# A change to a kernel

A Trainium2 kernel in raw Bass. Each change is traced through the code before it is run; then its result is given, and at the end why.

## The inputs

From the reference program:

~~~python
kernel_name = 'mk_conv_preact_d4_conv_nchw16_02b452'
~~~

The reference program's inputs, by name, type and shape:

~~~text
x: float32 [4, 16, 512, 512]
L0_conv_blk1_w1: float32 [1, 3, 5, 5]
L0_conv_blk1_b1: float32 [1]
L0_conv_blk1_w2: float32 [1, 3, 5, 5]
L0_conv_blk1_b2: float32 [1]
L0_conv_blk1_w3: float32 [1, 3, 5, 5]
L0_conv_blk1_b3: float32 [1]
L0_conv_blk1_a: float32 []
L0_conv_blk1_b: float32 []
L0_conv_blk1_c: float32 []
L0_conv_blk2_w1: float32 [1, 3, 5, 5]
L0_conv_blk2_b1: float32 [1]
L0_conv_blk2_w2: float32 [1, 3, 5, 5]
L0_conv_blk2_b2: float32 [1]
L0_conv_blk2_w3: float32 [1, 3, 5, 5]
L0_conv_blk2_b3: float32 [1]
L0_conv_blk2_a: float32 []
L0_conv_blk2_b: float32 []
L0_conv_blk2_c: float32 []
L1_conv_weight_int8: float32 [16, 16, 3, 3]
L1_conv_scale_weight: float32 [16]
L1_conv_bias: float32 [16]
L3_conv_w_real: float32 [16, 16, 3, 3]
L3_conv_w_imag: float32 [16, 16, 3, 3]
L3_conv_b_real: float32 [16]
L3_conv_b_imag: float32 [16]
~~~

## The kernel

This version passes the check below. Parts that the changes do not touch are left out, as marked.

~~~python
from contextlib import ExitStack
from dataclasses import dataclass
import numpy as np
import concourse.bass as bass
from concourse import mybir
F32 = mybir.dt.float32
F16 = mybir.dt.float16
ALU = mybir.AluOpType
ACT = mybir.ActivationFunctionType
AX = mybir.AxisListType
NB, NC, NH, NW = 4, 16, 512, 512
PAD = 8
# ... lines 13 to 25 left out
def constants():
# ... lines 27 to 57 left out
        r, ch = p // 16, p % 16
# ... lines 59 to 105 left out
    hcs = np.zeros((128, 4, 32), np.float32)
    hcs[:, :, 0:3] = np.stack([np.ones((128, 4)), np.cos(th * h), np.sin(th * h)], 2)
    c["hcs"] = hcs
    sn = np.zeros(NW)
# ... lines 110 to 117 left out
        self.sem, self.n = sem, 0
# ... lines 119 to 122 left out
def dram(t, off, ap):
    return bass.AP(tensor=t.tensor, offset=t.offset + off, ap=ap)
def over(t, dims):
    return bass.AP(tensor=t.tensor, offset=t.offset, ap=[list(t.ap[0])] + dims)
# ... lines 127 to 129 left out
class Kernel:
    def __init__(self, nc, top, a, k, out):
        self.nc, self.top, self.a, self.k, self.out = nc, top, a, k, out
# ... lines 133 to 136 left out
        self.x2 = nc.dram_tensor("x2", (NB, 128, NC, 4, NW), F32).ap()
        self.x3 = nc.dram_tensor("x3", (NB, 128, NC, 4, NW), F32).ap()
        self.wtab = nc.dram_tensor("wtab", (64, 128, 1792), F16).ap()
        self.mom = nc.dram_tensor("mom", (NB, 4, 3, NC, NW), F32).ap()
        sb = self.sb
        self.ones = sb(top, "ones", [128, 128], F32)
# ... lines 143 to 145 left out
        self.wq = sb(top, "wq", [128, 2, 3, 128], F16)
        self.whq = sb(top, "whq", [128, 2, 2, 128], F16)
        self.swq = sb(top, "swq", [128, 2], F32)
        self.bf = sb(top, "bf", [128, NC], F32)
        self.gm = sb(top, "gm", [128, 6, 96], F32)
        self.vm = sb(top, "vm", [48, 2, 6, 48], F16)
        self.sv = sb(top, "sv", [128, 2], F32)
        self.blhs = sb(top, "blhs", [2, 128], F32)
# ... lines 154 to 161 stand in the diff
    def ps(self, ctx, name, shape, dt=F32):
        return ctx.enter_context(self.nc.psum_tensor(name, shape, dt))
    def sem(self, name):
        return self.top.enter_context(self.nc.semaphore(name))
# ... lines 166 to 168 left out
        self.sem = sem
# ... lines 170 to 172 left out
    def step(self, v, ins):
        self.tick(ins)
        v.wait_ge(self.sem, self.tick.n)
        return self.tick.n
# ... lines 177 to 205 left out
def spread_p(p, ch_sem, marks, K, mv, psum, n, s_pe):
    p.wait_ge(ch_sem, marks[0])
    p.matmul(psum[:, 0:n], K.ones[:, :], mv[:, :, 0], start=True, stop=True).then_inc(s_pe, 1)
    p.wait_ge(ch_sem, marks[1])
    p.matmul(psum[:, 0:n], K.ones[:, :], K.f_t[0][:, 0:n], start=True, stop=True).then_inc(s_pe, 1)
def own(v, ch, K, dst, tab, tmp):
    mine = K.pt[:, 8:16]
    each = bass.AP(tensor=mine.tensor, offset=mine.offset, ap=[list(mine.ap[0]), [0, NB], [1, 8]])
    tv = tmp[:, 0:32].rearrange("p (b g) -> p b g", g=8)
    ch.step(v, v.tensor_tensor(tv, tab[:, 0:32].rearrange("p (b g) -> p b g", g=8), each, ALU.mult))
    ch.step(v, v.tensor_reduce(dst, tv, AX.X, ALU.add))
def layer0(K):
    nc, a, k, top = K.nc, K.a, K.k, K.top
    sb, ps, sem = K.sb, K.ps, K.sem
    xs, ys, x, x1 = K.xs, K.ys, K.x, K.x1
    f_t, rstd, ones, pt = K.f_t, K.rstd, K.ones, K.pt
    cscale, cbias, wq, swq, gm, vm, sv, blhs = K.cscale, K.cbias, K.wq, K.swq, K.gm, K.vm, K.sv, K.blhs
    NU = NB * 16
    NG = 8 * NB
    with ExitStack() as ctx:
        xin = [sb(ctx, f"a_x{i}", [128, 2, 2048], F32) for i in range(2)]
# ... lines 227 to 247 left out
        st = sb(ctx, "c_st", [128, 8, 6], F32)
        win = [sb(ctx, "c_w0", [128, 16, RW], F16)]
        with ExitStack() as inner:
# ... lines 251 to 261 left out
            p1 = ps(inner, "p1", [128, 512])
            p3 = ps(inner, "p3", [128, 3, 2, 512])
        win.append(sb(ctx, "c_w1", [128, 16, RW], F16))
        pp = ps(ctx, "c_p", [128, 4, 512])
# ... lines 266 to 274 left out
        c_pe, c_act, c_hi, c_lo, c_pad, c_bn, c_mm, c_ag = (sem("c_" + n) for n in ("pe", "act", "hi", "lo", "pad", "bn", "mm", "ag"))
        w_c, w_f, w_t, w_sel, w_hi = (sem("w_" + n) for n in ("c", "f", "t", "sel", "hi"))
        w_td = [sem(f"w_td{i}") for i in range(2)]
        ch = Chain(a_v)
        mark = {}
        def place(u):
            blk, r = divmod(u, NU)
# ... lines 282 to 286 left out
        def rows(t, u, m, row, chan):
            blk, b, p, half = place(u)
# ... lines 289 to 299 left out
        def xwin(u):
            return xin[u % 2][:, 0, :].rearrange("p (g w) -> p g w", w=NW)
# ... lines 302 to 315 left out
        with nc.Block() as block:
            @block.vector
            def _(v):
# ... lines 319 to 348 left out
                def square():
                    v.wait_ge(w_p, 1)
                    ch.step(v, v.tensor_copy(cc[:, :, :].rearrange("p b d -> p (b d)"), p1[0:96, 0:18]))
                    sq_ = c2[0:27, 8:26].rearrange("p (b d) -> p b d", b=2)
# ... lines 353 to 454 left out
                def table(ht, z):
# ... lines 456 to 467 left out
                    v.tensor_tensor(mwh[z][:, 1], mw[z][:, 1], mwh[z][:, 0], ALU.subtract).then_inc(w_f, 1)
                def halves(u, g):
# ... lines 470 to 479 left out
                    v.scalar_tensor_tensor(lo, tl[:, :], YS, hi, ALU.mult, ALU.subtract).then_inc(c_lo, 1)
                def total(u, g):
                    blk, b, p, half = place(u)
                    n, xw, tl = 4 * u + g, xwin(u), tt_[(4 * u + g) % 3]
                    v.wait_ge(c_act, n + 1)
                    if g == 0:
                        v.wait_ge(c_xd[u % 2], 32 * ((u - NU) // 2 + 1))
                    v.tensor_tensor(xw[:, g, :], tl[:, :], xw[:, g, :], ALU.add).then_inc(c_lo, 1)
                    v.wait_ge(c_lo, n + 1)
# ... lines 489 to 500 stand in the diff
                ch.step(v, v.memset(ones[:, :], 1.0))
                ch.step(v, v.memset(we[:, :, :, :], 0.0))
# ... lines 503 to 513 left out
                for u in range(2 * NU):
                    blk, b, p, half = place(u)
                    for g in range(4):
# ... lines 517 to 523 left out
                        if (u, g) in ((2, 2), (3, 1)):
                            mark["v", u] = ch.n
# ... lines 526 to 533 stand in the diff
                    p.wait_ge(a_v, mark["m", i])
                    p.matmul(ap[:, 0:1], ones[:, :], am[:, :, 0], start=True, stop=True).then_inc(a_p, 1)
                def p1_(i):
                    p.wait_ge(a_v, mark["d", i])
                    p.matmul(ap[:, 1:2], ones[:, :], d0, start=True, stop=True).then_inc(a_p, 1)
                def products(u, g):
                    blk, b, pr, half = place(u)
# ... lines 541 to 598 left out
            def _(s):
# ... lines 600 to 606 left out
                def evict(u, g):
                    blk, b, _, half = place(u)
# ... lines 609 to 612 left out
                    s.activation(tt_[n % 3][:, :], pp[:, n % 4, :], ACT.Tanh,
                                 bias=cbias[:, blk:blk + 1], scale=cscale[:, blk:blk + 1]).then_inc(c_act, 1)
# ... lines 615 to 681 left out
            def _(e):
# ... lines 683 to 695 left out
                def load(u):
                    blk, b, p, half = place(u)
                    src = ys if blk else xs
                    if u >= 2:
                        e.wait_ge(c_pe, 4 * (u - 1))
                    elif u == 1:
                        e.wait_ge(a_v, mark["wc"])
                    if blk:
                        r = 16 * b + 2 * min(7, p + 1) + 2
                        e.wait_ge(c_yd[0], n_ys(r))
                        e.wait_ge(c_yd[1], n_ys(r + 1))
                    else:
                        e.wait_ge(a_sd, n_xs(8 * b + min(7, p + 1) + 1))
                    if u == 0:
                        for g, gp, h8 in ((g, gp, h8) for g in range(4) for gp in range(2) for h8 in range(2)):
                            e.dma_start(win[0][gp + 2 * h8:128:4, 4 * g:4 * g + 4].rearrange("p k w -> p (k w)"),
                                        dram(xs, pair(0, gp, 0, 4 * g) + h8 * (8 * VP - RW), [[CP, 16], [RW, 2], [1, 4 * RW]])).then_inc(c_l0[g // 2], 16)
                        return
                    for gp in (0, 1) if p == 0 else (p + 1,):
                        for h8 in range(2):
                            e.dma_start(win[half][gp % 2 + 2 * h8:128:4].rearrange("p k w -> p (k w)"),
                                        dram(src, pair(b, gp, 0, 16 * half) + h8 * (8 * VP - RW), [[CP, 16], [RW, 2], [1, 16 * RW]])).then_inc(c_ld[half], 16)
# ... lines 718 to 724 stand in the diff
                    for m in range(2):
                        e.dma_start(xwin(u)[m::2], rows(x, u, m, NW, NH * NW)).then_inc(c_xd[u % 2], 16)
                def store_y(u):
                    blk, b, p, half = place(u)
                    e.wait_ge(c_pad, 2 * (u + 1))
                    for j in (0, 2, 1, 3):
                        y = yt[u % 2][32 * j:32 * j + 32].rearrange("p r l w -> p r (l w)")
                        for m, gp, slot in [(0, p, 1), (1, p + 1, 0)] + [(1, 0, 0)] * (p == 0) + [(0, 8, 1)] * (p == 7):
                            e.dma_start(dram(ys, pair(b, gp, slot, 16 * half + j), [[VP, 16], [4 * RW, 4], [1, RW]]), y[m::2]).then_inc(c_yd[u % 2], 16)
                def store_x1(u):
                    e.wait_ge(c_lo, 4 * u + 4)
                    blk, b, p, half = place(u)
                    for m, z in ((m, z) for m in range(2) for z in range(2)):
                        e.dma_start(dram(x1[b], (2 * p + m) * 4 * NW + (2 * half + z) * NW, [[4 * NC * NW, 64], [64 * 4 * NC * NW, 2], [1, NW]]),
                                    xwin(u)[m::2, 2 * z:2 * z + 2]).then_inc(c_1d[u % 2], 16)
# ... lines 740 to 762 left out
                for u in range(2 * NU):
                    blk, b, p, half = place(u)
# ... lines 765 to 783 left out
                for q in range(2):
                    e.wait_ge(c_1d[q], 64 * (NU // 2))
                    e.wait_ge(w_td[q], 16 * 32)
def layer1(K, F):
# ... lines 788 to 795 stand in the diff
        id32 = sb(ctx, "d_id", [128, 128], F32)
        mx = sb(ctx, "d_mx", [128, 2, 32], F32)
        mxt = sb(ctx, "d_mxt", [64, 1], F32)
        mxd = sb(ctx, "d_mxd", [64, 64], F32)
        sm = sb(ctx, "d_sm", [128, 40], F32)
        qm = sb(ctx, "d_qm", [128, 4], F32)
        qr = sb(ctx, "d_qr", [128, 4], F32)
        qb = sb(ctx, "d_qb", [128, 4], F32)
# ... lines 804 to 811 stand in the diff
        sx = sb(ctx, "d_sx", [128, 4, NW], F32)
        sq_ = sb(ctx, "d_sq", [128, 4, NW + 2], F16)
        qs = sb(ctx, "d_qs", [128, 2, 4], F32)
# ... lines 815 to 823 stand in the diff
        mark = {}
        with nc.Block() as block:
            @block.vector
            def _(v):
# ... lines 828 to 834 stand in the diff
                    v.wait_ge(d_c, i + 1)
                    v.tensor_scalar(q, q, 127.0, -127.0, ALU.min, ALU.max).then_inc(d_q, 1)
                def measure(n):
                    i, j = divmod(n, 4)
                    b, g = divmod(i, 16)
                    s = st[b % 2]
                    v.wait_ge(d_x, n + 1)
                    if (g, j) == (0, 0) and b >= 2:
                        v.wait_ge(d_ag, b - 1)
                    v.bn_stats(s[:, 4 * g + j, :], xin[i % NXD][:, j, :]).then_inc(d_bn, 1)
# ... lines 845 to 865 stand in the diff
                ch.step(v, v.tensor_scalar(sm[:, 1:2], sm[:, 0:1], 1.0 / 128, None, ALU.mult))
                ch.step(v, v.reciprocal(sm[:, 2:3], sm[:, 1:2]))
                ch.step(v, v.tensor_scalar(rstd[:, 0:32], rstd[:, 0:32], sm[:, 2:3], None, ALU.mult))
                ch.step(v, v.tensor_tensor(sm[:, 3:4], swq[:, 0:1], sm[:, 1:2], ALU.mult))
                own(v, ch, K, qm[:, :], mean, tmp)
                own(v, ch, K, qr[:, :], rstd, tmp)
                ch.step(v, v.scalar_tensor_tensor(qb[:, :], qm[:, :], -1.0, qr[:, :], ALU.mult, ALU.mult))
                mark["ready"] = ch.n
# ... lines 874 to 886 stand in the diff
                    for n in range(4 * i, 4 * i + 4):
# ... lines 888 to 890 left out
                measure(NT - 1)
# ... lines 892 to 908 stand in the diff
            @block.tensor
            def _(p):
                def halo(i):
                    h = hq[i % 3]
                    p.wait_ge(d_hd[i % 3], 128 * (i // 3 + 1))
                    if i >= 2:
                        p.wait_ge(d_x, 4 * (i - 1))
                    for jj in range(2):
                        for dx in range(2):
                            for wl in range(2):
# ... lines 919 to 925 stand in the diff
                    for j in range(4):
# ... lines 927 to 942 stand in the diff
                    p.wait_ge(d_v, mark[m])
# ... lines 944 to 957 stand in the diff
                    if i >= NR:
                        s.wait_ge(d_c, i - NR + 1)
                    s.activation(tq[i % NR][:, :, :], xin[i % NXD][:, :, :], ACT.Identity, bias=qb[:, b:b + 1], scale=qr[:, b:b + 1]).then_inc(d_n, 1)
                def whole(i):
                    t = tq[i % NR][:, :, :]
                    s.wait_ge(d_n, i + 1)
                    s.activation(t, t, ACT.Identity, bias=up[:, 0:1]).then_inc(d_r, 1)
                def small(i):
                    s.wait_ge(d_r, i + 1)
                    if i >= NQ:
                        s.wait_ge(d_pe, 4 * (i - NQ + 1))
                        s.wait_ge(d_h, i - NQ + 2)
                    s.activation(qt[i % NQ][:, :, 1:NW + 1], tq[i % NR][:, :, :], ACT.Identity, bias=down[:, 0:1]).then_inc(d_c, 1)
# ... lines 971 to 977 stand in the diff
                    if 0 <= i + 1 < NI:
# ... lines 979 to 986 stand in the diff
                q.memset(sx[:, :, :], 0.0).then_inc(d_z, 1)
                q.memset(up[:, :], MAGIC).then_inc(d_z, 1)
                q.memset(down[:, :], -MAGIC).then_inc(d_z, 1)
# ... lines 990 to 995 stand in the diff
            def _(e):
                def item(t, i):
                    b, g = divmod(i, 16)
                    return dram(t[b], g * 512 * NW, [[4 * NW, 128], [1, 4 * NW]])
                def load(i):
                    if i >= NXD:
# ... lines 1002 to 1007 stand in the diff
                def load_seams():
                    e.wait_ge(d_z, 1)
                    for b in range(NB):
                        for s_, row, j in ((0, 127, 1), (1, 0, 0)):
                            e.dma_start(sx[32 * b + 16 * s_:32 * b + 16 * s_ + 16, j:j + 3, :].rearrange("p a w -> p (a w)"),
                                        dram(K.x1[b], (row * NC * 4 + s_) * NW, [[4 * NW, 16], [1, 3 * NW]])).then_inc(d_sl, 16)
                def halo(i):
                    b, g = divmod(i, 16)
                    if i >= 3:
                        e.wait_ge(d_h, i - 2)
                    else:
                        e.wait_ge(d_z, 8 + 2 * NQ)
                    if g == 0:
                        e.wait_ge(d_v, mark["seam_q"])
                    if g < 15:
                        e.wait_ge(d_q, i + 2)
                    else:
                        e.wait_ge(d_q, i + 1)
                    above = qt[(i - 1) % NQ][112:128] if g else sq_[32 * b:32 * b + 16]
                    below = qt[(i + 1) % NQ][0:16] if g < 15 else sq_[32 * b + 16:32 * b + 32]
                    for z in range(2):
                        for t in range(2):
                            for s_, src in enumerate((above, below)):
                                p0 = 64 * z + 32 * t + 16 * s_
                                e.dma_start(hq[i % 3][p0:p0 + 16].rearrange("p a w -> p (a w)")[:, 0:2 * (NW + 2) - t],
                                            src[:, 2 * z:2 * z + 2].rearrange("p a w -> p (a w)")[:, t:]).then_inc(d_hd[i % 3], 16)
                e.dma_start(id32[:, :], k["id32"]).then_inc(d_id, 16)
# ... lines 1035 to 1037 left out
                e.dma_start(F.cs[:, :, :, :], dram(k["cs"], 0, [[0, 128], [1, 1024]])).then_inc(F.sem, 16)
                e.dma_start(F.hil[:, :, :, :, :], k["hil"]).then_inc(F.sem, 16)
                e.dma_start(F.phi[:, :, :], k["phi"]).then_inc(F.sem, 16)
                e.dma_start(F.id16[:, :], k["id16"]).then_inc(F.sem, 16)
                e.dma_start(F.bmov[:, :], k["bmov"].rearrange("a b c -> a (b c)")).then_inc(F.sem, 16)
                for i in range(NI + 2):
                    if i < NI:
                        halo(i)
                    if i >= 2:
# ... lines 1047 to 1066 stand in the diff
        vl = [sb(ctx, f"e_vl{i}", [128, 2, 4, NW], F16) for i in range(2)]
        st = [sb(ctx, f"e_st{i}", [128, 4, 6], F32) for i in range(2)]
        mo = [sb(ctx, f"e_mo{i}", [128, NW], F32) for i in range(2)]
        mv3 = sb(ctx, "e_mv", [128, 64, 2], F32)
# ... lines 1071 to 1077 stand in the diff
        ch = Chain(e_v)
        mark = {}
        def cols(j):
            return max(0, 128 * j - 8), min(512, 128 * j + 136)
# ... lines 1082 to 1094 stand in the diff
                        v.scalar_tensor_tensor(xi[:, hb, :], po[:, n % 3, :], 1.0 / (17 * GS), xi[:, hb, :], ALU.mult, ALU.add).then_inc(e_x, 1)
                        for h_ in ([hb - 1] if hb else []) + ([3] if hb == 3 else []):
                            v.wait_ge(e_x, 4 * i + h_ + 1)
                            if h_ == 0 and i >= 2:
                                v.wait_ge(e_ag, i - 1)
                            v.bn_stats(s[:, h_, :], xi[:, h_, :]).then_inc(e_bn, 1)
                    v.wait_ge(e_bn, 4 * (i + 1))
                    v.bn_aggr(mv3[:, i, :], s[:, :, :].rearrange("p a b -> p (a b)")).then_inc(e_ag, 1)
                bias = over(K.bf[:, :], [[0, NB], [1, NC]])
                two = over(mean[:, :], [[1, 32], [0, 2]])
                v3, v2 = nb[:, :].rearrange("p (b c) -> p b c", c=NC), nb[:, :].rearrange("p (t c) -> p t c", c=2)
# ... lines 1106 to 1111 stand in the diff
                    if 1 <= z <= NI:
                        second(z - 1)
                v.wait_ge(e_ag, NI)
                m3 = mv3[:, :, 0].rearrange("p (b c) -> p b c", c=NC)
                ch.step(v, v.tensor_tensor(m3, m3, bias, ALU.add))
                mark["sum"] = spread_v(v, ch, K, mv3, pv[:, 0, :], 64, e_p, 0)
                mi, vi = mean[:, :].rearrange("p (g c) -> p g c", c=2), f_t[1][:, :].rearrange("p (g c) -> p g c", c=2)
# ... lines 1119 to 1127 left out
                mark["rt"] = root(v, ch, e_rt, 1, ve, sq, r0, t, f_t[0][:, 0:32], rstd[:, 0:32], EPS5)
                ch.step(v, v.tensor_scalar(rstd[:, 0:32], rstd[:, 0:32], GS, None, ALU.mult))
            @block.tensor
            def _(p):
                def first(i):
                    h = hl[i % 3]
# ... lines 1134 to 1140 stand in the diff
                            p.wait_ge(e_vl, 3 * (i - 1) + wb)
                        for hb in range(4):
                            c0, c1 = cols(hb)
                            for l in range(2):
                                t = p.matmul(pg[:, c0:c1], h[:, l, hb, 128 * wb:128 * wb + 128], band[:, c0 - 128 * hb + 8:c1 - 128 * hb + 8],
                                             start=(hb == 0 and l == 0), stop=(hb == 3 and l == 1), skip_group_check=True)
                        t.then_inc(e_pv, 1)
                def second(i):
# ... lines 1149 to 1151 left out
                    for hb in range(4):
                        n = 4 * i + hb
                        pg = po[:, n % 3, :]
                        if n >= 3:
                            p.wait_ge(e_x, n - 2)
                        for wb in range(4):
                            c0, c1 = cols(wb)
                            for l in range(2):
                                t = p.matmul(pg[:, c0:c1], v[:, l, wb, 128 * hb:128 * hb + 128], band[:, c0 - 128 * wb + 8:c1 - 128 * wb + 8],
                                             start=(wb == 0 and l == 0), stop=(wb == 3 and l == 1), skip_group_check=True)
                        t.then_inc(e_po, 1)
                def third(i):
                    p.wait_ge(e_x, 4 * i + 4)
# ... lines 1165 to 1171 stand in the diff
                    if z < NI:
                        first(z)
# ... lines 1174 to 1179 left out
                spread_p(p, e_v, mark["sum"], K, mv3, pv[:, 0, :], 64, e_p)
            @block.scalar
            def _(s):
# ... lines 1183 to 1197 stand in the diff
                        s.wait_ge(e_pv, n + 1)
                        if wb == 0 and i >= 2:
                            s.wait_ge(e_po, 4 * (i - 1))
                        s.activation(vl[i % 2][:, 0, wb, :], pv[:, wb, :], ACT.Copy, scale=1.0 / 17).then_inc(e_vh, 1)
                        if wb == 0:
                            if i >= 2:
                                s.wait_ge(e_v0l, i - 1)
                            s.activation(v0[i % 2][:, :], pv[:, 0, :], ACT.Copy, scale=1.0 / 17).then_inc(e_v0, 1)
                def third(i):
                    s.wait_ge(e_pm, i + 1)
                    if i >= 2:
# ... lines 1209 to 1215 stand in the diff
                        first(z)
                    if z + 2 < NI:
                        prepare(z + 2)
                    if z >= 2:
                        third(z - 2)
                root_step(s, e_v, mark["rt"], e_rt, f_t[2][:, 0:32], f_t[3][:, 0:32])
            @block.gpsimd
# ... lines 1223 to 1231 stand in the diff
                    q.tensor_tensor(vl[z % 2][:, 1, 0, :], v0[z % 2][:, :], vl[z % 2][:, 0, 0, :], ALU.subtract).then_inc(e_v0l, 1)
                    if z + 2 < NI:
                        prepare(z + 2)
            @block.sync
            def _(e):
                def plane(t, i):
# ... lines 1238 to 1266 stand in the diff
    nc, k, out = K.nc, K.k, K.out
    sb, ps, sem = K.sb, K.ps, K.sem
    f_t, rstd, mean, pt = K.f_t, K.rstd, K.mean, K.pt
    gm, vm, sv, blhs, x3, mom = K.gm, K.vm, K.sv, K.blhs, K.x3, K.mom
    cs, ci, hil, phi, id16, bmov = F.cs, F.ci, F.hil, F.phi, F.id16, F.bmov
    NXF, LAG = 20, 6
    NI = NB + 64 * NB
    passes = ((0, 0), (1, 0), (0, 1))
    with ExitStack() as ctx:
# ... lines 1276 to 1278 left out
        xin = [sb(ctx, f"f_x{i}", [128, NW], F32) for i in range(NXF)]
        gt = [sb(ctx, f"f_g{i}", [128, NW], F32) for i in range(3)]
        hl = [sb(ctx, f"f_hl{i}", [128, 2, NB, 2, 256], F16) for i in range(3)]
# ... lines 1282 to 1285 left out
        wq = [w[:, 384:768].rearrange("p (l f n) -> p l f n", l=2, f=3) for w in wt]
# ... lines 1287 to 1297 left out
        io = [sem(f"f_io{i}") for i in range(NXF)]
        sl = [sem(f"f_sl{b}") for b in range(NB)]
# ... lines 1300 to 1304 left out
        ch = Chain(f_v)
        mark = {}
# ... lines 1307 to 1323 left out
        with nc.Block() as block:
            @block.vector
            def _(v):
                def sums(i):
                    xi = part(i, 0)
# ... lines 1329 to 1333 left out
                def low(i):
                    n, h = item(i)[2], place(i)[0]
                    v.wait_ge(f_hi, i + 1)
                    v.tensor_tensor(h[0:n, 1, :, 0:256], par(gt[i % 3][0:n, :]), h[0:n, 0, :, 0:256], ALU.subtract).then_inc(f_lo, 1)
# ... lines 1338 to 1356 left out
                def finish(i):
                    b, ht, n, is_sum = item(i)
                    a0, a1, xi = y0[i % 3], t1[i % 3], xin[i % NXF]
# ... lines 1360 to 1381 left out
                mark["ready"] = ch.step(v, v.scalar_tensor_tensor(fm[:, :, :], fm[:, :, :], -1.0, fr[:, :, :], ALU.mult, ALU.mult))
# ... lines 1383 to 1400 left out
            def _(p):
                def turn(i):
                    n, h = item(i)[2], place(i)[0]
                    tv = tp[:, :].rearrange("p (z n) -> p z n", n=128)
# ... lines 1405 to 1517 left out
            def _(s):
                def normal(i):
# ... lines 1520 to 1527 left out
                    s.activation(gt[i % 3][0:n, :], source(i)[0:n, :], ACT.Identity,
                                 bias=fm[0:n, v, b:b + 1], scale=fr[0:n, v, b:b + 1]).then_inc(f_g, 1)
# ... lines 1530 to 1535 left out
                def turn(i):
                    n = item(i)[2]
                    tv = tp[:, :].rearrange("p (z n) -> p z n", n=128)
# ... lines 1539 to 1564 left out
                def mix(i):
# ... lines 1566 to 1569 left out
                    for z in range(2):
                        s.activation(y0[i % 3][0:n, z], P[0:n, 0, 256 * z:256 * z + 256], ACT.Identity,
                                     bias=k_[0:n, 6 + z:7 + z], scale=inv(i)).then_inc(f_y0, 1)
# ... lines 1573 to 1607 left out
            def _(e):
                def load(i):
                    b, ht, n, is_sum = item(i)
                    if is_sum:
                        if b >= 2:
                            e.wait_ge(f_g, b - 1)
                        for z in range(4):
                            e.dma_start(part(b, z)[0:48, :], dram(mom[b, z], 0, [[NW, 48], [1, NW]])).then_inc(sl[b], 16)
                        return
                    if i >= NB + NXF:
                        e.wait_ge(io[i % NXF], 32 * ((i - NB) // NXF))
                    elif i >= 12:
                        e.wait_ge(f_g, NB)
                    e.dma_start(xin[i % NXF][:, :], dram(x3[b], 512 * (ht % 16) * NW + ht // 16 * NW, [[4 * NW, 128], [1, NW]])).then_inc(io[i % NXF], 16)
# ... lines 1622 to 1647 left out
                for i in range(NXF):
                    e.wait_ge(io[i], 32 * len([r for r in range(NB, NI) if r % NXF == i]))
@dataclass
class Tables:
    sem: object
    cs: object
    ci: object
    hil: object
# ... lines 1656 to 1661 stand in the diff
        layer0(K)
        F = Tables(
            sem=K.sem("f_const"),
            cs=K.sb(top, "f_cs", [128, 2, 2, 256], F32),
            ci=K.sb(top, "f_ci", [128, 2, 2, 256], F32),
            hil=K.sb(top, "f_hil", [128, 2, 2, 2, 260], F16),
# ... lines 1668 to 1676 stand in the diff
    from concourse.bass_utils import run_bass_kernel_spmd
    nc = bacc.Bacc("TRN2", target_bir_lowering=False, num_devices=1)
# ... lines 1679 to 1690 left out
~~~

## The check

Each version is built for the chip and then run in the instruction-level simulator with its race detector on. The run must end, and the outputs must be finite and agree with the reference within bounds. A version can fail by a data race, a semaphore race, a deadlock, NaN or inf, wrong values, a read of memory that it has not written, or a refusal by the build. The simulator fills memory that was never written with NaN and refuses most reads of bytes that still belong to an earlier tile.

## Change 1, to the kernel above

~~~diff
--- before.py
+++ after.py
@@ -154,8 +154,8 @@
         self.mean = sb(top, "mean", [128, 64], F32)
         self.rstd = sb(top, "rstd", [128, 64], F32)
         self.f_t = [sb(top, f"f_t{i}", [128, 64], F32) for i in range(6)]
-        self.x1min = sb(top, "x1min", [128, 64], F32)
-        self.x1max = sb(top, "x1max", [128, 64], F32)
+        self.x1min = sb(top, "x1min", [128, 256], F32)
+        self.x1max = sb(top, "x1max", [128, 256], F32)
         self.mv1 = sb(top, "mv1", [128, 32, 2], F32)
     def sb(self, ctx, name, shape, dt):
         return ctx.enter_context(self.nc.sbuf_tensor(name, shape, dt))
@@ -489,12 +489,13 @@
                     if g == 0 and half == 0 and u > NU:
                         v.wait_ge(c_ag, (u - NU) // 2)
                     v.bn_stats(st[:, 4 * half + g, :], xw[:, g, :]).then_inc(c_bn, 1)
-                def extremes(u):
+                def extremes(u, g):
+                    c = 4 * (u - NU) + g
+                    v.tensor_reduce(K.x1max[:, c:c + 1], xwin(u)[:, g, :], AX.X, ALU.max).then_inc(c_mm, 1)
+                    v.tensor_reduce(K.x1min[:, c:c + 1], xwin(u)[:, g, :], AX.X, ALU.min).then_inc(c_mm, 1)
+                def gather(u):
                     blk, b, p, half = place(u)
                     r = u - NU
-                    flat = xwin(u).rearrange("p g w -> p (g w)")
-                    v.tensor_reduce(K.x1max[:, r:r + 1], flat, AX.X, ALU.max).then_inc(c_mm, 1)
-                    v.tensor_reduce(K.x1min[:, r:r + 1], flat, AX.X, ALU.min).then_inc(c_mm, 1)
                     if half == 1:
                         v.wait_ge(c_bn, 4 * (r + 1))
                         v.bn_aggr(K.mv1[:, r // 2, :], st[:, :, :].rearrange("p a b -> p (a b)")).then_inc(c_ag, 1)
@@ -526,8 +527,10 @@
                         if table_of(u) is not None and g % 2 == 0:
                             table(table_of(u), g // 2)
                         (total if blk else halves)(u, g)
+                        if blk:
+                            extremes(u, g)
                     if blk:
-                        extremes(u)
+                        gather(u)
             @block.tensor
             def _(p):
                 def p0(i):
@@ -718,7 +721,7 @@
                 def load_res(u):
                     r = u - NU
                     if r >= 2:
-                        e.wait_ge(c_mm, 2 * (r - 1))
+                        e.wait_ge(c_mm, 8 * (r - 1))
                         e.wait_ge(c_1d[u % 2], 64 * (r // 2))
                     else:
                         e.wait_ge(a_lo, NG - 1 + u % 2)
@@ -788,8 +791,8 @@
     nc, k = K.nc, K.k
     sb, ps, sem = K.sb, K.ps, K.sem
     f_t, rstd, mean, ones, pt = K.f_t, K.rstd, K.mean, K.ones, K.pt
-    swq, wq, whq = K.swq, K.wq, K.whq
-    NXD, NQ, NR, AHEAD = 10, 6, 3, 7
+    swq, wq, whq, xin, d_io = K.swq, K.wq, K.whq, F.ring, F.io
+    NXD, NQ, NR, AHEAD = len(F.ring), 6, 3, 7
     NI = NB * 16
     NT = 4 * NI
     with ExitStack() as ctx:
@@ -804,8 +807,7 @@
         up = sb(ctx, "d_up", [128, 1], F32)
         down = sb(ctx, "d_down", [128, 1], F32)
         pp = ps(ctx, "d_pp", [128, 8, 512])
-        p1 = pp[:, 0, :]
-        xin = [sb(ctx, f"d_x{i}", [128, 4, NW], F32) for i in range(NXD)]
+        p1, p2 = pp[:, 0, :], pp[:, 1, :]
         tq = [sb(ctx, f"d_t{i}", [128, 4, NW], F32) for i in range(NR)]
         qt = [sb(ctx, f"d_q{i}", [128, 4, NW + 2], F16) for i in range(NQ)]
         hq = [sb(ctx, f"d_h{i}", [128, 2, NW + 2], F16) for i in range(3)]
@@ -815,9 +817,8 @@
         qv = sb(ctx, "d_qv", [128, 2], F32)
         st = [sb(ctx, f"d_st{i}", [128, 64, 6], F32) for i in range(2)]
         mv = sb(ctx, "d_mv", [128, NB, 2], F32)
-        d_io = [sem(f"d_io{i}") for i in range(NXD)]
         d_hd = [sem(f"d_hd{i}") for i in range(3)]
-        d_sl, d_sn, d_sr, d_sc, d_z, d_c = (sem("d_" + n) for n in ("sl", "sn", "sr", "sc", "z", "c"))
+        d_sl, d_z, d_c, d_m = (sem("d_" + n) for n in ("sl", "z", "c", "m"))
         d_id, d_v, d_p, d_rt, d_n, d_r, d_q, d_h, d_pe, d_x, d_bn, d_ag = (
             sem("d_" + n) for n in ("idl", "v", "p", "rt", "n", "r", "q", "h", "pe", "x", "bn", "ag"))
         ch = Chain(d_v)
@@ -828,7 +829,10 @@
                 def close(n):
                     i, j = divmod(n, 4)
                     xj = xin[i % NXD][:, j, :]
-                    v.wait_ge(d_pe, n + 1)
+                    if i < 2:
+                        v.wait_ge(d_h, i + 1)
+                    else:
+                        v.wait_ge(d_pe, n + 1)
                     v.scalar_tensor_tensor(xj, pp[:, 4 * (i % 2) + j, :], sm[:, 3:4], xj, ALU.mult, ALU.add).then_inc(d_x, 1)
                 def clip(i):
                     q = qt[i % NQ][:, :, :].rearrange("p a w -> p (a w)")
@@ -845,21 +849,21 @@
                     if (g, j) == (15, 3):
                         v.wait_ge(d_bn, n + 1)
                         v.bn_aggr(mv[:, b, :], s[:, :, :].rearrange("p a b -> p (a b)")).then_inc(d_ag, 1)
+                for t_, (tab, op, sg) in enumerate(((K.x1max, ALU.max, 1.0), (K.x1min, ALU.min, -1.0))):
+                    tv = tab[:, :].rearrange("p (u h) -> p u h", h=8)
+                    ch.step(v, v.tensor_reduce(mx[:, t_, :], tv, AX.X, op))
+                    mark["mx"] = ch.step(v, v.tensor_scalar(mx[:, t_, :], mx[:, t_, :], sg, None, ALU.mult))
                 mark["sum1"] = spread_v(v, ch, K, K.mv1, p1, 32, d_p, 0)
+                v.wait_ge(d_id, 16)
+                v.wait_ge(d_m, 1)
+                ch.step(v, v.tensor_reduce(mxt[:, :], p2[0:64, 0:128], AX.X, ALU.max))
+                mark["mxd"] = ch.step(v, v.tensor_scalar(mxd[:, :], id32[0:64, 0:64], mxt[:, 0:1], None, ALU.mult))
                 ve, sq, r0, t = (z[:, 0:32] for z in f_t[2:6])
                 mark["rt1"] = root(v, ch, d_rt, 1, ve, sq, r0, t, f_t[1][:, 0:32], rstd[:, 0:32], EPS5)
-                for t_, (tab, op, sg) in enumerate(((K.x1max, ALU.max, 1.0), (K.x1min, ALU.min, -1.0))):
-                    tv = tab[:, :].rearrange("p (u h) -> p u h", h=2)
-                    ch.step(v, v.tensor_reduce(mx[:, t_, :], tv, AX.X, op))
-                    mark["mx"] = ch.step(v, v.tensor_scalar(mx[:, t_, :], mx[:, t_, :], sg, None, ALU.mult))
-                v.wait_ge(d_id, 16)
-                v.wait_ge(d_p, 3)
-                ch.step(v, v.tensor_reduce(mxt[:, :], p1[0:64, 0:128], AX.X, ALU.max))
-                mark["mxd"] = ch.step(v, v.tensor_scalar(mxd[:, :], id32[0:64, 0:64], mxt[:, 0:1], None, ALU.mult))
                 tmp, big = f_t[0], f_t[1]
-                v.wait_ge(d_p, 4)
-                ch.step(v, v.tensor_tensor(big[:, 0:32], p1[:, 0:32], mean[:, 0:32], ALU.subtract))
-                ch.step(v, v.tensor_tensor(big[:, 32:64], p1[:, 32:64], mean[:, 0:32], ALU.add))
+                v.wait_ge(d_m, 2)
+                ch.step(v, v.tensor_tensor(big[:, 0:32], p2[:, 0:32], mean[:, 0:32], ALU.subtract))
+                ch.step(v, v.tensor_tensor(big[:, 32:64], p2[:, 32:64], mean[:, 0:32], ALU.add))
                 for z in range(2):
                     ch.step(v, v.tensor_tensor(big[:, 32 * z:32 * z + 32], big[:, 32 * z:32 * z + 32], rstd[:, 0:32], ALU.mult))
                 ch.step(v, v.tensor_reduce(sm[:, 0:1], big[:, 0:64], AX.X, ALU.max))
@@ -874,13 +878,18 @@
                 for z, own_q in enumerate((qr, qb)):
                     ch.step(v, v.tensor_tensor(qs[:, z, :], own_q[:, :], pt[:, 46:50], ALU.mult))
                 mark["seam"] = ch.step(v, v.tensor_reduce(qv[:, :], qs[:, :, :], AX.X, ALU.add))
-                clip(0), clip(1)
-                v.wait_ge(d_sc, 1)
-                q = sq_[:, :, :].rearrange("p a w -> p (a w)")
-                ch.step(v, v.tensor_scalar(q, q, 127.0, -127.0, ALU.min, ALU.max))
+                v.wait_ge(d_sl, 128)
+                v.wait_ge(d_z, 3)
+                s4 = sx[:, :, :].rearrange("p a w -> p (a w)")
+                q4 = sq_[:, :, :].rearrange("p a w -> p (a w)")
+                ch.step(v, v.tensor_scalar(s4, s4, qv[:, 0:1], qv[:, 1:2], ALU.mult, ALU.add))
+                ch.step(v, v.tensor_scalar(s4, s4, up[:, 0:1], None, ALU.add))
+                ch.step(v, v.tensor_scalar(sq_[:, :, 1:NW + 1], sx[:, :, :], down[:, 0:1], None, ALU.add))
+                v.wait_ge(d_z, 5)
+                ch.step(v, v.tensor_scalar(q4, q4, 127.0, -127.0, ALU.min, ALU.max))
                 for j, s_ in ((0, 1), (3, 0)):
                     mark["seam_q"] = ch.step(v, v.tensor_scalar(sq_[:, j, :], sq_[:, j, :], pt[:, 44 + s_:45 + s_], None, ALU.mult))
-                clip(2)
+                clip(0), clip(1), clip(2)
                 for i in range(NI):
                     if i + 3 < NI:
                         clip(i + 3)
@@ -892,17 +901,16 @@
                 w8, rhs = pt[:, 16:24], f_t[0]
                 v.wait_ge(d_ag, NB)
                 ch.step(v, v.tensor_scalar(mv[:, :, 0], mv[:, :, 0], swq[:, 1:2], None, ALU.add))
-                for b in range(NB):
-                    mark["own1"] = ch.step(v, v.tensor_scalar(rhs[:, 8 * b:8 * b + 8], w8, mv[:, b, 0:1], None, ALU.mult))
-                v.wait_ge(d_p, 5)
+                each, r4 = over(w8, [[0, NB], [1, 8]]), rhs[:, 0:32].rearrange("p (b g) -> p b g", g=8)
+                mark["own1"] = ch.step(v, v.tensor_tensor(r4, over(mv[:, :, :], [[2, NB], [0, 8]]), each, ALU.mult))
+                v.wait_ge(d_p, 3)
                 ch.step(v, v.tensor_copy(mean[:, 0:32], p1[:, 0:32]))
                 own(v, ch, K, qm[:, :], mean, f_t[1])
                 ch.step(v, v.tensor_tensor(qm[:, :], mv[:, :, 0], qm[:, :], ALU.subtract))
                 ch.step(v, v.tensor_tensor(qm[:, :], qm[:, :], qm[:, :], ALU.mult))
                 ch.step(v, v.tensor_tensor(qm[:, :], qm[:, :], mv[:, :, 1], ALU.add))
-                for b in range(NB):
-                    mark["own2"] = ch.step(v, v.tensor_scalar(rhs[:, 8 * b:8 * b + 8], w8, qm[:, b:b + 1], None, ALU.mult))
-                v.wait_ge(d_p, 6)
+                mark["own2"] = ch.step(v, v.tensor_tensor(r4, over(qm[:, :], [[1, NB], [0, 8]]), each, ALU.mult))
+                v.wait_ge(d_p, 4)
                 ch.step(v, v.tensor_copy(f_t[1][:, 0:32], p1[:, 0:32]))
                 mark["rt2"] = root(v, ch, d_rt, 2, ve, sq, r0, t, f_t[1][:, 0:32], rstd[:, 0:32], EPS5)
                 ch.step(v, v.tensor_scalar(rstd[:, 0:32], rstd[:, 0:32], GS, None, ALU.mult))
@@ -919,7 +927,7 @@
                                 for z in range(2):
                                     q = slice(64 * z, 64 * z + 64)
                                     t = p.matmul(pp[:, 4 * (i % 2) + 2 * z + jj, :], whq[q, wl, dx, :], h[q, jj, 2 * dx:2 * dx + NW],
-                                                 start=(dx == 0 and wl == 0), stop=False, tile_position=(64 * z, 0))
+                                                 start=(i >= 2 and dx == 0 and wl == 0), stop=(i < 2 and dx == 1 and wl == 1), tile_position=(64 * z, 0))
                     t.then_inc(d_h, 1)
                 def tiles(i):
                     p.wait_ge(d_q, i + 1)
@@ -927,16 +935,18 @@
                         for dx in range(3):
                             for wl in range(2):
                                 t = p.matmul(pp[:, 4 * (i % 2) + j, :], wq[:, wl, dx, :], qt[i % NQ][:, j, dx:dx + NW],
-                                             start=False, stop=(dx == 2 and wl == 1))
+                                             start=(i < 2 and dx == 0 and wl == 0), stop=(i >= 2 and dx == 2 and wl == 1))
                         t.then_inc(d_pe, 1)
-                spread_p(p, d_v, mark["sum1"], K, K.mv1, p1, 32, d_p)
                 p.wait_ge(d_id, 16)
                 p.wait_ge(d_v, mark["mx"])
-                p.transpose(p1[0:64, 0:128], mx[:, :, :].rearrange("p a b -> p (a b)"), id32[:, :]).then_inc(d_p, 1)
+                p.transpose(p2[0:64, 0:128], mx[:, :, :].rearrange("p a b -> p (a b)"), id32[:, :]).then_inc(d_m, 1)
+                spread_p(p, d_v, mark["sum1"], K, K.mv1, p1, 32, d_p)
                 p.wait_ge(d_v, mark["mxd"])
-                p.matmul(p1[:, 0:64], ones[0:64, :], mxd[:, :], start=True, stop=True).then_inc(d_p, 1)
+                p.matmul(p2[:, 0:64], ones[0:64, :], mxd[:, :], start=True, stop=True).then_inc(d_m, 1)
                 p.wait_ge(d_v, mark["ready"])
-                for i in range(NI):
+                tiles(0), tiles(1)
+                halo(0), halo(1)
+                for i in range(2, NI):
                     halo(i)
                     tiles(i)
                 for m in ("own1", "own2"):
@@ -944,14 +954,6 @@
                     p.matmul(p1[:, 0:32], ones[:, :], f_t[0][:, 0:32], start=True, stop=True).then_inc(d_p, 1)
             @block.scalar
             def _(s):
-                def seam():
-                    s.wait_ge(d_sl, 128)
-                    s.wait_ge(d_v, mark["seam"])
-                    s.activation(sx[:, :, :], sx[:, :, :], ACT.Identity, bias=qv[:, 1:2], scale=qv[:, 0:1]).then_inc(d_sn, 1)
-                    s.wait_ge(d_sn, 1)
-                    s.activation(sx[:, :, :], sx[:, :, :], ACT.Identity, bias=up[:, 0:1]).then_inc(d_sr, 1)
-                    s.wait_ge(d_sr, 1)
-                    s.activation(sq_[:, :, 1:NW + 1], sx[:, :, :], ACT.Identity, bias=down[:, 0:1]).then_inc(d_sc, 1)
                 def scale_in(i):
                     b, g = divmod(i, 16)
                     s.wait_ge(d_io[i % NXD], 32 * (i // NXD) + 16)
@@ -971,7 +973,7 @@
                 ve, sq = (z[:, 0:32] for z in f_t[2:4])
                 root_step(s, d_v, mark["rt1"], d_rt, ve, sq)
                 s.wait_ge(d_v, mark["ready"])
-                s.wait_ge(d_z, 8 + 2 * NQ)
+                s.wait_ge(d_z, 5 + 2 * NQ)
                 for i in range(-2, NI):
                     if i + 2 < NI:
                         scale_in(i + 2)
@@ -979,8 +981,6 @@
                         whole(i + 1)
                     if i >= 0:
                         small(i)
-                    if i == 1:
-                        seam()
                 root_step(s, d_v, mark["rt2"], d_rt, ve, sq)
             @block.gpsimd
             def _(q):
@@ -990,6 +990,7 @@
                 for t in [sq_] + qt:
                     q.memset(t[:, :, 0:1], 0.0).then_inc(d_z, 1)
                     q.memset(t[:, :, NW + 1:NW + 2], 0.0).then_inc(d_z, 1)
+                q.wait_ge(d_v, mark["ready"])
                 for t in hq:
                     q.memset(t[:, :, :], 0.0).then_inc(d_z, 1)
             @block.sync
@@ -1002,6 +1003,12 @@
                         e.wait_ge(d_io[i % NXD], 32 * (i // NXD))
                         e.wait_ge(d_bn, 4 * (i - NXD + 1))
                     e.dma_start(xin[i % NXD][:, :, :].rearrange("p a w -> p (a w)"), item(K.x1, i)).then_inc(d_io[i % NXD], 16)
+                def load_plane(i):
+                    r = NI + i
+                    e.wait_ge(d_io[r % NXD], 32 * (r // NXD))
+                    e.wait_ge(d_bn, 4 * (r - NXD + 1))
+                    e.dma_start(xin[r % NXD][:, :, :].rearrange("p a w -> p (a w)"),
+                                dram(K.x2[0], 4 * i * NW, [[4 * NC * NW, 128], [1, 4 * NW]])).then_inc(d_io[r % NXD], 16)
                 def store(i):
                     e.wait_ge(d_x, 4 * (i + 1))
                     e.dma_start(item(K.x2, i), xin[i % NXD][:, :, :].rearrange("p a w -> p (a w)")).then_inc(d_io[i % NXD], 16)
@@ -1047,20 +1054,23 @@
                         store(i - 2)
                     if i + AHEAD < NI:
                         load(i + AHEAD)
+                    elif i < NI:
+                        load_plane(i + AHEAD - NI)
                 for i in range(NXD):
                     e.wait_ge(d_io[i], 32 * len([r for r in range(NI) if r % NXD == i]))
-def layer2(K):
+def layer2(K, F):
     nc, k = K.nc, K.k
     sb, ps, sem = K.sb, K.ps, K.sem
     f_t, rstd, mean = K.f_t, K.rstd, K.mean
     x2, x3, mom = K.x2, K.x3, K.mom
-    NXE = 8
+    xin, e_io = F.ring, F.io
+    NXE = len(xin)
     NI = NB * NC
+    R0, AHEAD = NB * 16, 7
     with ExitStack() as ctx:
         band = sb(ctx, "e_band", [128, 144], F16)
         hcs = sb(ctx, "e_hcs", [128, 4, 32], F32)
         nb = sb(ctx, "e_nb", [128, NI], F32)
-        xin = [sb(ctx, f"e_x{i}", [128, 4, NW], F32) for i in range(NXE)]
         gt = [sb(ctx, f"e_g{i}", [128, 4, NW], F32) for i in range(2)]
         hl = [sb(ctx, f"e_hl{i}", [128, 2, 4, NW], F16) for i in range(3)]
         v0 = [sb(ctx, f"e_v0{i}", [128, NW], F32) for i in range(2)]
@@ -1071,7 +1081,6 @@
         pv = ps(ctx, "e_pv", [128, 4, 512])
         po = ps(ctx, "e_po", [128, 3, 512])
         pm = ps(ctx, "e_pm", [128, 512])
-        e_io = [sem(f"e_io{i}") for i in range(NXE)]
         e_ms = [sem(f"e_ms{i}") for i in range(2)]
         e_c, e_v, e_p, e_rt, e_g, e_hi, e_lo, e_pv, e_vh, e_v0, e_v0l, e_vl, e_po, e_x, e_bn, e_ag, e_pm, e_mo = (
             sem("e_" + n) for n in ("c", "v", "p", "rt", "g", "hi", "lo", "pv", "vh", "v0", "v0l", "vl", "po", "x", "bn", "ag", "pm", "mo"))
@@ -1082,13 +1091,17 @@
         with nc.Block() as block:
             @block.vector
             def _(v):
+                def low():
+                    for hb in range(4):
+                        v.wait_ge(e_hi, hb + 1)
+                        v.tensor_tensor(hl[0][:, 1, hb], gt[0][:, hb], hl[0][:, 0, hb], ALU.subtract).then_inc(e_lo, 1)
                 def first(i):
                     for wb in range(1, 4):
                         n = 4 * i + wb
                         v.wait_ge(e_vh, n + 1)
                         v.scalar_tensor_tensor(vl[i % 2][:, 1, wb, :], pv[:, wb, :], 1.0 / 17, vl[i % 2][:, 0, wb, :], ALU.mult, ALU.subtract).then_inc(e_vl, 1)
                 def second(i):
-                    xi, s = xin[i % NXE], st[i % 2]
+                    xi, s = xin[(R0 + i) % NXE], st[i % 2]
                     for hb in range(4):
                         n = 4 * i + hb
                         v.wait_ge(e_po, n + 1)
@@ -1106,6 +1119,7 @@
                 ch.step(v, v.tensor_copy(v2, two))
                 ch.step(v, v.tensor_tensor(v3, bias, v3, ALU.subtract))
                 mark["nb"] = ch.step(v, v.tensor_tensor(v2, v2, over(rstd[:, :], [[1, 32], [0, 2]]), ALU.mult))
+                low()
                 for z in range(NI + 2):
                     if z < NI:
                         first(z)
@@ -1134,7 +1148,7 @@
                     for wb in range(4):
                         pg = pv[:, wb, :]
                         if wb == 0:
-                            p.wait_ge(e_lo, i + 1)
+                            p.wait_ge(e_lo, i + 4)
                             if i:
                                 p.wait_ge(e_v0, i)
                         elif i:
@@ -1165,7 +1179,7 @@
                     if i:
                         p.wait_ge(e_mo, i)
                     for hb in range(4):
-                        t = p.matmul(pm[32 * hb:32 * hb + 32, :], hcs[:, hb, :], xin[i % NXE][:, hb, :], start=True, stop=True, tile_position=(0, 32 * hb))
+                        t = p.matmul(pm[32 * hb:32 * hb + 32, :], hcs[:, hb, :], xin[(R0 + i) % NXE][:, hb, :], start=True, stop=True, tile_position=(0, 32 * hb))
                     t.then_inc(e_pm, 1)
                 p.wait_ge(e_c, 32)
                 for z in range(NI + 2):
@@ -1183,15 +1197,23 @@
                 def prepare(i):
                     b, c = divmod(i, NC)
                     t_ = 8 * b + c // 2
-                    xi, g, h = xin[i % NXE], gt[i % 2], hl[i % 3]
-                    s.wait_ge(e_io[i % NXE], 32 * (i // NXE) + 16)
+                    xi, g, h = xin[(R0 + i) % NXE], gt[i % 2], hl[i % 3]
+                    s.wait_ge(e_io[(R0 + i) % NXE], 32 * ((R0 + i) // NXE) + 16)
                     if i >= 2:
-                        s.wait_ge(e_lo, i - 1)
+                        s.wait_ge(e_lo, i + 2)
                     s.activation(g[:, :, :], xi[:, :, :], ACT.Identity, bias=nb[:, i:i + 1], scale=rstd[:, t_:t_ + 1]).then_inc(e_g, 1)
-                    s.wait_ge(e_g, i + 1)
+                    s.wait_ge(e_g, i + 4)
                     if i >= 3:
                         s.wait_ge(e_pv, 4 * (i - 2))
                     s.activation(h[:, 0], g[:, :, :], ACT.Copy).then_inc(e_hi, 1)
+                def prepare_first():
+                    s.wait_ge(e_io[R0 % NXE], 32 * (R0 // NXE) + 16)
+                    for hb in range(5):
+                        if hb < 4:
+                            s.activation(gt[0][:, hb], xin[R0 % NXE][:, hb], ACT.Identity, bias=nb[:, 0:1], scale=rstd[:, 0:1]).then_inc(e_g, 1)
+                        if hb:
+                            s.wait_ge(e_g, hb)
+                            s.activation(hl[0][:, 0, hb - 1], gt[0][:, hb - 1], ACT.Copy).then_inc(e_hi, 1)
                 def first(i):
                     for wb in range(4):
                         n = 4 * i + wb
@@ -1209,7 +1231,7 @@
                         s.wait_ge(e_ms[i % 2], 48 * (i // 2))
                     s.activation(mo[i % 2][:, :], pm[:, :], ACT.Copy).then_inc(e_mo, 1)
                 s.wait_ge(e_v, mark["nb"])
-                prepare(0)
+                prepare_first()
                 prepare(1)
                 for z in range(NI + 2):
                     if z < NI:
@@ -1223,9 +1245,8 @@
             def _(q):
                 def prepare(i):
                     h = hl[i % 3]
-                    q.wait_ge(e_hi, i + 1)
+                    q.wait_ge(e_hi, i + 4)
                     q.tensor_tensor(h[:, 1], gt[i % 2][:, :, :], h[:, 0], ALU.subtract).then_inc(e_lo, 1)
-                prepare(0)
                 prepare(1)
                 for z in range(NI):
                     q.wait_ge(e_v0, z + 1)
@@ -1238,29 +1259,28 @@
                     b, c = divmod(i, NC)
                     return dram(t[b], 4 * c * NW, [[4 * NC * NW, 128], [1, 4 * NW]])
                 def load(i):
+                    r = R0 + i
+                    e.wait_ge(e_io[r % NXE], 32 * (r // NXE))
                     if i >= NXE:
-                        e.wait_ge(e_io[i % NXE], 32 * (i // NXE))
                         e.wait_ge(e_ag, i - NXE + 1)
-                    e.dma_start(xin[i % NXE][:, :, :].rearrange("p a w -> p (a w)"), plane(x2, i)).then_inc(e_io[i % NXE], 16)
+                    e.dma_start(xin[r % NXE][:, :, :].rearrange("p a w -> p (a w)"), plane(x2, i)).then_inc(e_io[r % NXE], 16)
                 def store(i):
                     b, c = divmod(i, NC)
                     e.wait_ge(e_x, 4 * i + 4)
                     e.wait_ge(e_pm, i + 1)
-                    e.dma_start(plane(x3, i), xin[i % NXE][:, :, :].rearrange("p a w -> p (a w)")).then_inc(e_io[i % NXE], 16)
+                    e.dma_start(plane(x3, i), xin[(R0 + i) % NXE][:, :, :].rearrange("p a w -> p (a w)")).then_inc(e_io[(R0 + i) % NXE], 16)
                     e.wait_ge(e_mo, i + 1)
                     for t in range(3):
                         e.dma_start(mom[b, :, t, c, :], mo[i % 2][t:t + 97:32, :]).then_inc(e_ms[i % 2], 16)
-                for i in range(4):
-                    load(i)
                 e.dma_start(band[:, :], k["band"]).then_inc(e_c, 16)
                 e.dma_start(hcs[:, :, :], k["hcs"]).then_inc(e_c, 16)
                 for z in range(NI + 2):
                     if z >= 2:
                         store(z - 2)
-                    if z + 4 < NI:
-                        load(z + 4)
+                    if AHEAD <= z + 6 < NI:
+                        load(z + 6)
                 for i in range(NXE):
-                    e.wait_ge(e_io[i], 32 * (NI // NXE))
+                    e.wait_ge(e_io[i], 32 * len([r for r in range(R0 + NI) if r % NXE == i]))
                 for i in range(2):
                     e.wait_ge(e_ms[i], 48 * (NI // 2))
 def layer3(K, F):
@@ -1656,6 +1676,8 @@
     phi: object
     id16: object
     bmov: object
+    ring: list
+    io: list
 def build(nc, a, k, out):
     with ExitStack() as top:
         K = Kernel(nc, top, a, k, out)
@@ -1668,9 +1690,13 @@
             phi=K.sb(top, "f_phi", [128, 64, 128], F16),
             id16=K.sb(top, "f_id", [128, 128], F16),
             bmov=K.sb(top, "f_bm", [2, 512], F32),
+            ring=[],
+            io=[K.sem(f"d_io{i}") for i in range(10)],
         )
-        layer1(K, F)
-        layer2(K)
+        with ExitStack() as two:
+            F.ring.extend(K.sb(two, f"d_x{i}", [128, 4, NW], F32) for i in range(10))
+            layer1(K, F)
+            layer2(K, F)
         layer3(K, F)
 def kernel(**inputs):
     import concourse.bacc as bacc
~~~

### Trace

1. Hunks, in order.
 - `x1min`/`x1max` grow from 64 to 256 columns.
 - Layer 0: `extremes(u, g)` reduces one row of 512 and adds 2 to `c_mm` per (u, g). `bn_aggr` moves to `gather`, and `load_res` waits `8 * (r - 1)`.
 - Layer 1: the ring and `d_io` come from `F`, and p2 is bank 1.
 - Layer 1: `d_m` is new, while `d_sn`, `d_sr` and `d_sc` go. The min/max work moves ahead of `spread_v`.
 - Layer 1: the seam arithmetic moves from scalar to vector. Loops of `tensor_scalar` become broadcast `tensor_tensor`, and `d_p` is renumbered.
 - Layer 1: items 0 and 1 run tiles before halo, so their start/stop flags and the wait in `close` change. The `hq` memsets wait for "ready".
 - Layer 1: `load_plane` prefetches x2 planes 0 to 6.
 - Layer 2: the ring is indexed by R0 + i, and item 0 is split into four pieces by `prepare_first` (scalar) and `low` (vector). `e_g`, `e_hi` and `e_lo` are offset by 3.
 - `build`: the ring and its semaphores are shared by layers 1 and 2.

2. Layer 0 extremes. c = 4*(u-64)+g covers 0 to 255. Does the reduce read `xw[:, g]` before the add lands? `total` runs first on the same engine and holds `v.wait_ge(c_lo, n + 1)` after the add. For r = 2, `load_res` needs c_mm >= 8, which is all eight reductions of u-2. In layer 1, `"p (u h) -> p u h", h=8` gives 32 groups of 8, matching `mx[:, t_, :]` of 32. Those counts agree.

3. p1 and p2. PE order is transpose (`d_m` 1), spread (`d_p` 1, 2), then the mxd matmul (`d_m` 2). Vector reads p2 after `d_m` 1, then ticks mxd, and only then does PE overwrite p2. Can tiles(0) write banks 0 and 1 during a vector read? "ready" comes after the last p2 read, and PE waits on it. own1 and own2 then make `d_p` 3 and 4, as vector waits. No bank conflict is left there.

4. Tiles before halo. For i = 0, each bank j gets `start` on dx=0, wl=0 of tiles, and stop comes from halo with dx=1, wl=1. Bank 2z+jj takes four halo matmuls without start, so they add. `close(0)` waits `d_h` 1, raised by the last halo(0) matmul; the Trainium skill's TensorE page says matmuls complete in program order, so tiles(0) and all halo(0) matmuls are done. halo(2) reuses banks 0 to 3 after `d_x` 4. Does sync stall? halo(0) needs `d_q` 2 and seam_q; vector does the seam, then clip(0), clip(1), clip(2), and waits only on `d_sl`, `d_z` and `d_c`. No cycle forms.

5. Seam on vector. `d_z` order is sx 1, up 2, down 3, sq_ pads 4 and 5, qt up to 17, hq up to 20. Waits of 3, 5, 17 (5 + 2*6) and 20 (8 + 2*6) match. The three `tensor_scalar` steps are chained with waits and use [128,1] scalars. The full-width clip reads the pads after `d_z` 5. The hq memsets wait for "ready", which does not depend on hq. This closes.

6. Broadcast operands. `over(mv[:, :, :], [[2, NB], [0, 8]])` takes the mean at stride 2 over NB = 4, repeated 8 times; `each` gives w8 per b. Output r4 is [128,4,8], and shapes agree.

7. Ring across layers. `load_plane` runs for i = 57 to 63, so r = 64 to 70 and slots 4 to 9 and 0. For r = 64 the wait is `d_io[4]` >= 192, six loads and six stores (items 4 to 54). For r = 70 it is 224 on slot 0, and store(60) was issued at i = 62. Is batch 0 of x2 (items 0 to 15) in DRAM? Sync already waited 32*(r//10) for r up to 63, covering stores up to item 53. Layer 1's final waits (192 or 224) are met before the extra 16 can arrive, since each plane load first waits for the same value.

8. Layer 2 ring. Item 0: slot 4, value 208 = 192 + 16. load(7): r = 71, slot 1, wait 224. load(10): r = 74, wait 224 = 192 + 16 + 16, with store(0) issued at z = 2, two passes earlier. `e_ag` 1 covers the old reader, and the store waited `e_pm`. The last wait is 13 or 12 times 32 over 128 items. Layer 2 gains 16 KiB of ring; printed buffers come to about 190 KiB against 208 KiB, with left-out ones small.

9. `e_g` and `e_hi`. Only scalar raises them: four for item 0, then one each, so item i ends at i+4. `s.wait_ge(e_g, hb)` inside `prepare_first` precedes the Copy of piece hb-1, which is right.

10. `e_lo`. Previously only gpsimd raised it. Now `low` on vector does `v.tensor_tensor(hl[0][:, 1, hb], ...).then_inc(e_lo, 1)` four times, each after `e_hi` hb+1. Gpsimd's `prepare(1)` also does `.then_inc(e_lo, 1)`, after `q.wait_ge(e_hi, i + 4)`, that is 5. Question: can gpsimd add its 1 before vector's fourth?
 - Scalar goes from `prepare_first()` directly to `prepare(1)`, whose `e_lo` wait is skipped for i < 2. It never waits on vector's `low`.
 - So `e_hi` can reach 5 while vector still sits in piece 3. Gpsimd's queue has no wait on vector before `prepare(1)`.
 - Then e_lo = 4 can be 3 from vector plus 1 from gpsimd.

11. Waits that use it: PE `first(0)` has `p.wait_ge(e_lo, i + 4)` = 4 and then reads `h[:, l, hb, ...]` for all four hb of hl[0]. Scalar's `prepare(2)` waits e_lo >= 4 before overwriting gt[0], which `low` still reads at hb = 3. Neither wait identifies vector's fourth increment. The engines are unsynchronized by the Trainium skill's architecture page, so usual timing (gpsimd's pass starts after another whole activation) is no order. For i = 1 the value 5 needs every increment, so the ambiguity is at 4 alone.

12. Does another line order the two? Vector's later `first(0)` waits `e_vh`, which follows PE's pass, too late. The `e_v` nb mark precedes both. None closes it.

13. Weighing. Layers 0 and 1, the ring and the flags close by counts. The open place is `e_lo` with two unordered producers and a wait at 4. On likely timing the numbers would still come out right, so the race detector would be what stops it: a wait that different increments can meet. The data races on hl[0] and gt[0] follow only from that ambiguity. The forecast is a semaphore race in layer 2.

Verdict before the run: it fails with a semaphore race (chance of passing: 12 in 100).

### Result

The version failed with a semaphore race.

~~~text
SemaphoreRace: Pool (I-80407) increments semaphore 181:e_lo from 4 to 5 and is not ordered after PE (I-73940)'s wait for it >= 4, which can be met by DVE (I-72287) (incremented it to 1), DVE (I-72289) (incremented it to 2), DVE (I-72291) (incremented it to 3), DVE (I-72293) (incremented it to 4) and also by DVE (I-72287) (incremented it to 1), DVE (I-72289) (incremented it to 2), DVE (I-72291) (incremented it to 3) and this update: on hardware the wait may pass after either.
~~~

## Trying a fix

Step 10 found this fault: the message's DVE increments of e_lo to 1 to 4 are the four in `low`, the Pool update comes from `prepare(1)`, and PE's wait for 4 is `first(0)`. Pool must wait for DVE's four; that also covers scalar's wait for 4 from step 11.

~~~diff
--- before.py
+++ after.py
@@ -1248,4 +1248,5 @@
                     q.wait_ge(e_hi, i + 4)
                     q.tensor_tensor(h[:, 1], gt[i % 2][:, :, :], h[:, 0], ALU.subtract).then_inc(e_lo, 1)
+                q.wait_ge(e_lo, 4)
                 prepare(1)
                 for z in range(NI):
~~~

Only DVE can bring e_lo to 4 now, and Pool's update to 5 follows the four increments that PE and scalar count, so it is safe beside both waits. `low` needs only e_hi 1 to 4 from `prepare_first`, so the new wait closes no cycle. Later Pool updates keep their order and counts. The remaining risk is a fault in layer 2 or 3 that the stop hid; the ring counts recount correctly. Chance of passing: 88 in 100.

The patched version passed the check.

The pass confirms that ordering Pool behind DVE's four increments removes the race; the patched version was not run on a chip. It cures the fault and gives up the overlap of Pool's subtraction for item 1 with `low`. "Pool must wait for DVE's four" is too strict: by the rule, `low` could instead raise a semaphore of its own, on which PE's `first(0)` and scalar's `prepare(2)` wait for 4, and Pool would then need no wait for DVE.

## Why change 1 failed

The rule that decides is the message's: an increment that a `wait_ge` does not count, but that could help meet it in place of one that it counts, has to be ordered after that wait, or after the increments that it counts. Before the change gpsimd alone raised the semaphore, in its own order. The Trainium skill's architecture page says engines synchronise only through semaphores, so a chip run could be harmed; likely rare, since Pool follows scalar's whole item 1 (not run).

The trace in hindsight. Step 10 decided it: two producers of `e_lo`, with 3 + 1 making 4.

Step 11 is false in "the value 5 needs every increment". Once PE passes at 4 without vector's fourth, `first(0)` on PE and scalar needs nothing further from vector. Scalar's `prepare(2)` then passes its own wait for 4 and `e_hi` reaches 6. Pool's `prepare(2)` makes 3 + 2 = 5, so "at 4 alone" fails too. In the patched version Pool adds nothing before vector's four, so neither mix can arise.

Other recounted numbers hold: 192, 208 and 224, `d_z` 5, 17 and 20, `c_mm` 8. Step 8's "left-out ones small" rested on unprinted lines. Step 13's likely timing was a guess. The pass of the patched version leaves layers 0 and 1, the ring and the flags unfaulted in the simulator.

To carry over. When two engines raise one semaphore, as when one item of a pipeline moves to another engine but keeps its semaphore, check each wait value for every mix of increments that reaches it. Each increment that a `wait_ge` does not count, but that could help meet it in place of one that it counts, must be ordered after the wait or after the increments that it counts.
